# A change to a kernel

A Trainium2 kernel in raw Bass. Each change is traced through the code before it is run; then its result is given, and at the end why.

## The inputs

From the reference program:

~~~python
kernel_name = 'mk_seq_postln_d2_jaxref_r8_99eb1a'
~~~

The reference program's inputs, by name, type and shape:

~~~text
L0_attn_x: float32 [2, 1024, 128]
L0_attn_Wq: float32 [512, 128]
L0_attn_Wk: float32 [512, 128]
L0_attn_Wv: float32 [1024, 128]
L0_attn_Wg: float32 [1024, 128]
L0_attn_Wo: float32 [128, 1024]
L0_attn_gn_weight: float32 [1024]
L0_attn_gn_bias: float32 [1024]
L0_ffn_norm1_w: float32 [128]
L0_ffn_norm2_w: float32 [128]
L0_ffn_Wq: float32 [128, 128]
L0_ffn_Wdkv: float32 [64, 128]
L0_ffn_Wuk: float32 [128, 64]
L0_ffn_Wuv: float32 [128, 64]
L0_ffn_Wo: float32 [128, 128]
L0_ffn_ln_g: float32 [64]
L0_ffn_ln_b: float32 [64]
L0_ffn_gate_w: float32 [4, 128]
L0_ffn_gate_b: float32 [4]
L0_ffn_W1: float32 [4, 512, 128]
L0_ffn_b1: float32 [4, 512]
L0_ffn_W2: float32 [4, 128, 512]
L0_ffn_b2: float32 [4, 128]
L1_attn_Wq: float32 [128, 128]
L1_attn_bq: float32 [128]
L1_attn_Wk: float32 [128, 128]
L1_attn_bk: float32 [128]
L1_attn_Wv: float32 [128, 128]
L1_attn_bv: float32 [128]
L1_attn_Wo: float32 [128, 128]
L1_ffn_weight: float32 [128, 128]
~~~

## The kernel

This version passes the check below. Parts that the changes do not touch are left out, as marked.

~~~python
from contextlib import ExitStack
from itertools import accumulate
import concourse.bass as bass
from concourse import mybir
import numpy as np
F32 = mybir.dt.float32
BF16 = mybir.dt.bfloat16
I32 = mybir.dt.int32
U32 = mybir.dt.uint32
ALU = mybir.AluOpType
ACT = mybir.ActivationFunctionType
AX = mybir.AxisListType
P = 128
B, T = 2, 1024
NT = T // P
NTILE = B * NT
RH, RD, RV = 8, 64, 128
AH, AD = 16, 8
HG = 4
NG = AH // HG
NS = 3
VW = 32
KV = 64
NE, HID = 4, 512
EM = HID // P
PARTS = 3
HALF = 64
Q_OF, K_OF = (0, 0, 0, 1, 1, 1, 2), (0, 1, 2, 0, 1, 2, 0)
NPROD = len(Q_OF)
SROWS = NPROD * AD
# ... lines 31 to 35 left out
QSCALE = AD ** -0.5
C = 512
QT = C // P
MAXIMA = HG * QT
O_LAG, N_LAG, Y_LAG = 2, 4, 6
SORTED = NT + NE - 1
W1S = 4
# ... lines 43 to 47 left out
def constants():
# ... lines 49 to 82 left out
    for k in range(2):
        step = HALF * k + lane[:, None] + 1
# ... lines 85 to 94 left out
    k_rows, q_rows = np.ones((EROWS - SROWS, 2, T), dtype=f), np.zeros((2, 2, 2, C), dtype=f)
    k_rows[PARTS:] = 0
    k_rows[PARTS, :, T - 1], k_rows[PARTS + 1, :, 0] = NEG, NEG
# ... lines 98 to 103 stand in the diff
    return w.reshape(AH, 2, AD // 2, -1)[:, ::-1].reshape(AH * AD, -1)
def layout(x):
# ... lines 106 to 130 left out
    w2 = a["L0_ffn_W2"].reshape(NE, P, EM, P)
# ... lines 132 to 141 left out
        self.tensor, self.words, self.at, self.most = tensor, words, 0, 0
    def tile(self, *shape, dtype=F32, rows=P):
        n = int(np.prod(shape))
        words = n if dtype != BF16 else (n + 1) // 2
        a = self.tensor[0:rows, self.at:self.at + words]
        self.at += words
        self.most = max(self.most, self.at)
        assert self.at <= self.words, (self.at, self.words)
        if dtype != F32:
            a = a.bitcast(dtype)
        if len(shape) == 1:
            return a
        names = " ".join("abcde"[:len(shape)])
        sizes = {k: s for k, s in zip("abcde", shape)}
        return a.rearrange(f"p ({names}) -> p {names}", **sizes)
def build(nc, d, out, phases=5):
    ctx = ExitStack()
    with ctx:
        words = 52000
        A = Arena(ctx.enter_context(nc.sbuf_tensor("arena", [P, words], F32)), words)
        PS = ctx.enter_context(nc.psum_tensor("banks", [P, 8, 512], F32))
        def sem(name):
            return ctx.enter_context(nc.semaphore(name))
        def bank(b):
            return PS[:, b, :]
        def pair(q):
# ... lines 168 to 175 stand in the diff
        identb = masks[:, 9, :]
        stats = A.tile(NTILE, 6)
# ... lines 178 to 182 left out
        xss, xrr = A.tile(NTILE), A.tile(NTILE)
        U = A.tile(NTILE, P)
# ... lines 185 to 204 left out
        on = A.tile(RH, P)
# ... lines 206 to 209 left out
        A.at = common_end
        Qs = [A.tile(2, 2, C, dtype=BF16) for _ in range(NS)]
        Ks = [A.tile(2, T, dtype=BF16) for _ in range(NS)]
        tw, twp, twn = A.tile(P), A.tile(P), A.tile(P)
        tsum, tsc, thalf = A.tile(1), A.tile(1), A.tile(1)
        ones = A.tile(P)
# ... lines 216 to 225 stand in the diff
        On = A.tile(NT, P)
        OT = A.tile(T)
        pick_at = A.at
# ... lines 229 to 235 stand in the diff
        lvar, lrs, ltmp = A.tile(NT), A.tile(NT), A.tile(NT)
        at = A.at
        A.at = turned_at
        hn_, hT = [A.tile(4, P) for _ in range(2)], [A.tile(C) for _ in range(2)]
        rot1, rot2 = ([A.tile(C) for _ in range(2)] for _ in range(2))
        assert A.at <= turned_at + PROBS * HG * C
        A.at = max(at, retention_end)
        latent_at = A.at
        wq2, wuk2 = A.tile(2, P), A.tile(2, P, rows=KV)
        wdkv, wuv = A.tile(KV), A.tile(P, rows=KV)
        norms, lnp = A.tile(2), A.tile(2, rows=KV)
        lst, lmv = A.tile(NT, 6), A.tile(NT, 2)
        latent_end = A.at
        wout = A.tile(P)
        table_at = A.at
# ... lines 251 to 269 stand in the diff
        hotb = A.tile(NT + 1, NE, dtype=BF16)
        rank, over, need, start = A.tile(NT, NE), A.tile(NE, NT), A.tile(NE), A.tile(NE)
        slot_f, slot_i = A.tile(NT), A.tile(NT, dtype=U32)
        past, whose = A.tile(SORTED + 1, NE - 1), A.tile(SORTED + 1)
        A.at += -A.at % 4
# ... lines 275 to 287 stand in the diff
        dve_step, pool_step, act_step = sem("dve_step"), sem("pool_step"), sem("act_step")
        xT_done, xT_copied = sem("xT_done"), sem("xT_copied")
# ... lines 290 to 303 left out
        e_normed, xs_cleared = sem("e_normed"), sem("sorted_rows_cleared")
        t_abs, t_ones, t_quant = sem("t_abs"), sem("t_ones"), sem("t_quant")
        t_rstd, t_normed, t_odd = sem("t_rstd"), sem("t_normed"), sem("t_odd")
        load2, x_ready, x_squared = sem("load_latent"), sem("x_ready"), sem("x_squared")
        counts = {}
        def chain(eng, s):
            def link(ins):
                counts[s.name] = counts.get(s.name, 0) + 1
                ins.then_inc(s, 1)
                eng.wait_ge(s, counts[s.name])
# ... lines 314 to 317 left out
        def rsqrt(eng, link, y, v, tmp, fused=True):
# ... lines 319 to 342 left out
        def spread(a, n, w):
            return a.unsqueeze(2).to_broadcast([P, n, w])
# ... lines 345 to 351 left out
        def layer_norm(dve, link, eps, lo=0, hi=NTILE):
# ... lines 353 to 370 left out
        def _(sp):
            sp.dma_start(ident, d["c_ident"]).then_inc(load["x_first"], 16)
# ... lines 373 to 384 left out
            sp.dma_start(wo, d["r_wo"]).then_inc(load["wo"], 16)
            sp.dma_start(gn, d["r_gn"]).then_inc(load["wo"], 16)
# ... lines 387 to 396 stand in the diff
                e.wait_ge(s, n)
        @block.tensor
        def _(pe):
# ... lines 400 to 650 left out
        load_gate, load_picks = sem("load_gate"), sem("load_picks")
# ... lines 652 to 660 left out
        padded = sem("padded")
        stack = [sem(f"stack_loaded_{k}") for k in range(NS)]
        stack_late = [sem(f"late_queries_loaded_{k}") for k in range(NS)]
        mrow = [sem(f"max_rows_loaded_{k}") for k in range(2)]
        ones_loaded = sem("ones_loaded")
        ring_full, ring_dve, ring_act = sem("ring_full"), sem("ring_used_by_dve"), sem("ring_used_by_act")
        score_done, exp_done, av_done = sem("score_done"), sem("exp_done"), sem("av_done")
        o_copied, mx_ready, m_split = sem("o_copied"), sem("mx_ready"), sem("m_split")
# ... lines 669 to 675 stand in the diff
        MS = 2 * BLOCKS
        RING = (4, 6)
        SCORES, AV_BANK = 3, 3
# ... lines 679 to 685 stand in the diff
        def first_unit(m):
            return sum(tiles(k) for k in range(m))
# ... lines 688 to 701 left out
            return max(u - LEADS[1], CROSS - 7 + NT // 2)
# ... lines 703 to 722 stand in the diff
            for u in range(NU):
                scans.setdefault(scanned(u), []).append(u)
            for m in range(MS):
                end = first_unit(m + 1)
# ... lines 727 to 741 left out
            for s in range(min(scans), NU + Y_LAG + 2):
                pairs = [("A", (u, x)) for u in scans.get(s, []) for x in range(2)]
                for x in range(2):
                    if 0 <= s < NU:
                        seq.append(("S", (s, x)))
                    seq += pairs[x * len(pairs) // 2:(x + 1) * len(pairs) // 2]
                    if 0 < s <= NU:
                        seq.append(("V", (s - 1, x)))
# ... lines 750 to 756 stand in the diff
        by_act = list(accumulate(int(e[0] in BY_ACT or e[0] in BY_BOTH) for e in ring))
        def emptied(eng, r):
            if ring[r][0] not in BY_ACT:
                eng.wait_ge(ring_dve, by_dve[r])
            if ring[r][0] in BY_ACT or ring[r][0] in BY_BOTH:
                eng.wait_ge(ring_act, by_act[r])
        def taken(eng, kind, k):
            emptied(eng, place[kind, k])
        def parted(eng, kind, m):
            eng.wait_ge(pj[kind], B * 2 + m + 1)
# ... lines 767 to 770 left out
        def attention():
            def ring_bank(r):
                return RING[r % len(RING)]
            @block.sync
            def _(sp):
                def store_parts(l, b):
                    for c in range(2):
                        cols = slice(c * C, (c + 1) * C)
# ... lines 779 to 792 left out
                def load_stack(n, part):
# ... lines 794 to 796 left out
                    if n > 1:
                        at = LOAD_AT.get(n, (0, 8) if l else (4, 7))
                        sp.wait_ge(score_done, HG * max(first_unit(2 * (n - 2)) + at[part], 1))
                    for r in range(2):
                        rows, odd = slice(HALF * r, HALF * r + SROWS), slice(g * HG + r, (g + 1) * HG, 2)
                        q_rows = q_dram[l, b].rearrange("(h d) i t -> (d i) h t", d=AD)[:, odd, :]
                        k_rows = k_dram[l, b].rearrange("(h d) i t -> (d i) h t", d=AD)[:, odd, :]
                        if part == 0:
                            sp.dma_start(Ks[k][rows], k_rows).then_inc(stack[k], 16)
                        else:
                            sp.dma_start(Qs[k][rows, 0], q_rows[:, :, 0:C]).then_inc(stack[k], 16)
                    if part == 1:
                        for r in range(2):
                            rows, odd = slice(HALF * r, HALF * r + SROWS), slice(g * HG + r, (g + 1) * HG, 2)
# ... lines 811 to 825 stand in the diff
                        whose_i[0:1, 0, :], (mybir.EngineType.SP,), min_val=0, max_val=(NE - 1) * HID,
                        skip_runtime_bounds_check_because="a count of at most 3 of 3 comparisons, times 512")
                    return values
                def load_w1(b, i, steer):
                    z = b * SORTED + i
# ... lines 831 to 845 stand in the diff
                def route(b, paced):
                    steer = load_steer(b)
                    for i in range(W1S):
# ... lines 849 to 863 stand in the diff
                sp.dma_start(bv, d["a_bv"].to_broadcast([P, P])).then_inc(load4, 16)
                load_all(5)
# ... lines 866 to 871 stand in the diff
                load_picks_of(1)
                load_all(10)
                taken(sp, "Y", (1, 1))
# ... lines 875 to 880 stand in the diff
                sp.wait_ge(score_done, scored(MS - 3))
                sp.dma_start(tw, d["t_w"]).then_inc(load5, 16)
            @block.gpsimd
            def _(pool):
# ... lines 885 to 897 stand in the diff
                        for i in range(PARTS):
                            rows = Qs[n % NS][SROWS + i:SROWS + i + HALF + 1:HALF, c].rearrange("r x (j q) -> r (x j) q", q=P)
                            g_.dma_start(rows, nmp[k % 2][:, i, :]).then_inc(mrow[k % 2], 16)
                    elif kind == "norm":
                        t = slice(k * NT, (k + 1) * NT)
# ... lines 903 to 909 stand in the diff
                        for t in range(NT):
                            g_.indirect_dma_start(xs_dram[k], bass.IndirectOffsetOnAxis(slot_i[:, t:t + 1], 0),
                                                  hn[:, t, :], None).then_inc(e_sorted[k], 16)
# ... lines 913 to 931 stand in the diff
                        t = slice(k * NT, (k + 1) * NT)
                        pool.wait_ge(x_statted, 2 * (k + 1))
                        link(g_.tensor_scalar(rstd[:, t], mv[:, t, 1], 1e-5, None, ALU.add))
                        root_of(g_, link, newt[:, 1, t], rstd[:, t], newt[:, 0, t]).then_inc(x_rooted, 1)
                    elif kind == "k_rem":
# ... lines 937 to 939 left out
                        g_.tensor_tensor(rem[1][k % 2], kq[1][k % 2], parts[1][k % 2][:, 0, :],
                                         ALU.subtract).then_inc(pj["k_rem"], 1)
                    elif kind == "k_part2":
                        parted(pool, "k_part1", k)
                        g_.tensor_tensor(parts[1][k % 2][:, 2, :], rem[1][k % 2], parts[1][k % 2][:, 1, :],
                                         ALU.subtract).then_inc(pj["k_part2"], 1)
# ... lines 946 to 948 left out
            def _(pe):
# ... lines 950 to 952 left out
                steer = [None] * B
                why = "a count of at most 3 of 3 comparisons, times 512"
                for kind, k in order():
                    if kind in RINGED:
                        r = place[kind, k]
                        bk = bank(ring_bank(r))
# ... lines 959 to 992 left out
                    elif kind == "S":
# ... lines 994 to 1006 left out
                        for par in range(2):
                            rows = slice(HALF * par, HALF * par + bottom)
# ... lines 1009 to 1013 left out
                        for z in range(2 * diag):
                            for par in range(2):
                                rows = slice(HALF * par, HALF * (par + 1))
# ... lines 1017 to 1020 left out
                    elif kind == "V":
# ... lines 1022 to 1025 left out
                        if x == 0:
                            pe.wait_ge(exp_done, HG * (u + 1))
                            if kt == 0:
# ... lines 1029 to 1035 stand in the diff
                        for h in range(HG if o < end else 0):
                            ins = nc.tensor.matmul(PS[h * VW:(h + 1) * VW, AV_BANK, o:end], V[:, b, kt, HG * g + h, :],
                                                   Pr[u % PROBS][:, h, o:end],
# ... lines 1039 to 1041 left out
                    elif kind == "O":
# ... lines 1043 to 1045 left out
                        ins.then_inc(ring_full, 1)
                    elif kind == "N":
# ... lines 1048 to 1051 left out
                        ins.then_inc(ring_full, 1)
                    elif kind == "Y":
# ... lines 1054 to 1057 left out
                        for t in range(QT):
                            ins = nc.tensor.matmul(bk[:, t * P:(t + 1) * P], OT[:, c * C + t * P:c * C + (t + 1) * P],
                                                   wout, start=True, stop=True)
                        ins.then_inc(ring_full, 1)
                    elif kind == "H":
# ... lines 1063 to 1072 stand in the diff
                            ins = nc.tensor.matmul(bk[:, t * NE:(t + 1) * NE], h2T[:, t * P:(t + 1) * P],
                                                   gate, start=True, stop=True)
                        ins.then_inc(ring_full, 1)
                    elif kind == "C":
# ... lines 1077 to 1085 left out
                        ins.then_inc(ring_full, 1)
                    elif kind == "x":
# ... lines 1088 to 1094 stand in the diff
                        if i == 0:
                            pe.wait_ge(e_steered, b + 1)
                            _, steer[b] = nc.values_load_multi_w_load_instructions(
                                whose_i[0:1, 0, :], (mybir.EngineType.PE,), min_val=0, max_val=(NE - 1) * HID,
                                skip_runtime_bounds_check_because=why)
                        u = b * SORTED + i
                        pe.wait_ge(load_w1s[u % W1S], 16 * (u // W1S + 1))
                        taken(pe, "x", (b, i // 4))
# ... lines 1103 to 1120 stand in the diff
                    elif kind in ("k", "q"):
                        pe.wait_ge(load4, 48)
                        taken(pe, "D", k)
                        nc.tensor.matmul(bk, wqkv[:, "qk".index(kind), :], hT1[k % 2], start=True, stop=True) \
                          .then_inc(ring_full, 1)
                    elif kind == "v":
# ... lines 1127 to 1130 left out
                        ins.then_inc(ring_full, 1)
                    elif kind == "W":
                        pe.wait_ge(t_abs, 1)
                        pe.wait_ge(t_ones, 1)
                        nc.tensor.matmul(bk[:, 0:1], ones, tsum, start=True, stop=True).then_inc(ring_full, 1)
# ... lines 1136 to 1148 left out
            def _(act):
                link = chain(act, act_step)
                s_ = nc.scalar
                for kind, k in order():
# ... lines 1153 to 1167 left out
                    elif kind == "V":
                        u, x = k
                        m, kt = us[u]
                        if x == 1 and kt == tiles(m) - 1:
                            act.wait_ge(av_done, u + 1)
                            if m >= 2:
                                act.wait_ge(ring_full, place["O", m - 2] + 1)
                            s_.activation(osb[:, m % 2, :], bank(AV_BANK), ACT.Copy).then_inc(o_copied, 1)
                    elif kind == "square":
                        b, q = k
                        taken(act, "Y", (b, q // 2))
                        for i in range(b * NT + 2 * q, b * NT + 2 * q + 2):
                            ins = s_.activation(sq, U[:, i, :], ACT.Square, accum_out=xss[:, i:i + 1])
                            if i % 2 == 0:
# ... lines 1182 to 1191 stand in the diff
                        b, g = k
# ... lines 1193 to 1199 stand in the diff
                        r = place[kind, k]
                        act.wait_ge(ring_full, r + 1)
# ... lines 1202 to 1208 stand in the diff
                        r = place[kind, k]
                        act.wait_ge(ring_full, r + 1)
                        if k >= 2:
                            parted(act, "k_rem", k - 2)
                        s_.activation(kq[1][k % 2], bank(ring_bank(r)), ACT.Identity, bias=bqk[:, 1:2]) \
                          .then_inc(ring_act, 1)
                    elif kind in ("k_part0", "q_part0"):
# ... lines 1216 to 1218 left out
                        s_.activation(parts[w][k % 2][:, 0, :], kq[w][k % 2], ACT.Copy).then_inc(pj[kind], 1)
# ... lines 1220 to 1224 left out
            def _(dve):
                v_ = nc.vector
                link = chain(dve, dve_step)
                steer = [None] * B
                for kind, k in order():
                    if kind in RINGED and kind not in BY_ACT:
                        r = place[kind, k]
                        bk = bank(ring_bank(r))
                        dve.wait_ge(ring_full, r + 1)
                    if kind == "A":
# ... lines 1235 to 1240 left out
                        v_.tensor_reduce(of, two_banks, AX.X, ALU.max).then_inc(ring_dve, 1)
                        if x == HG // 2 - 1 and j == tiles(m) - 1:
                            taken(dve, "A", k)
                            one, two = (mx[m % 2][:, kc, :] for kc in range(2))
# ... lines 1245 to 1258 stand in the diff
                        o4 = bk.rearrange("p (t h e) -> p t h e", t=QT, h=HG)
                        link(v_.reciprocal(rden, o4[:, :, :, AD]))
                        dst = On[:, QT * c:QT * (c + 1), HG * AD * g:HG * AD * (g + 1)]
                        v_.tensor_tensor(dst.rearrange("p t (h e) -> p t h e", h=HG), o4[:, :, :, 0:AD],
                                         rden.unsqueeze(3).to_broadcast([P, QT, HG, AD]),
                                         ALU.mult).then_inc(ring_dve, 1)
                        taken(dve, "O", k)
                    elif kind == "N":
                        b, c = k
                        v_.tensor_copy(OT[:, c * C:(c + 1) * C], bk).then_inc(ring_dve, 1)
                    elif kind == "Y":
                        b, c = k
                        t = slice(b % B * NT + QT * c, b % B * NT + QT * (c + 1))
# ... lines 1272 to 1278 stand in the diff
                        v_.memset(hotb[:, NT:, :], 0.0)
                        v_.memset(start[:, 0:1], 0.0)
# ... lines 1281 to 1322 left out
                    elif kind == "h":
                        b, i = k
# ... lines 1325 to 1331 stand in the diff
                        b, i = k
                        if i == 0:
                            dve.wait_ge(e_steered, b + 1)
# ... lines 1335 to 1341 stand in the diff
                        dve.wait_ge(x_summed, 2 * b + c + 1)
                        for i in range(b * NT + QT * c, b * NT + QT * (c + 1)):
                            ins = v_.bn_stats(stats[:, i, :], X[:, i, :])
                        link(ins)
                        for i in range(b * NT + QT * c, b * NT + QT * (c + 1)):
# ... lines 1347 to 1354 stand in the diff
                    elif kind == "D":
                        v_.tensor_copy(hT1[k % 2], bk).then_inc(ring_dve, 1)
                    elif kind == "q":
                        if k >= 2:
                            parted(dve, "q_part0", k - 2)
                        v_.tensor_scalar(kq[0][k % 2], bk, bqk[:, 0:1], QSCALE, ALU.add, ALU.mult).then_inc(ring_dve, 1)
                    elif kind == "q_rem":
# ... lines 1362 to 1364 left out
                        v_.tensor_tensor(rem[0][k % 2], kq[0][k % 2], parts[0][k % 2][:, 0, :],
                                         ALU.subtract).then_inc(pj["q_rem"], 1)
# ... lines 1367 to 1459 left out
        def pad_values(pool):
            pads = V[:, :, :, :, AD:VW].rearrange("p b t h e -> p (b t h) e")
            nc.gpsimd.memset(pads[:, :, 0:1], 1.0)
            nc.gpsimd.memset(pads[:, :, 1:VW - AD], 0.0).then_inc(padded, 1)
        def latent_projections():
            @block.sync
            def _(sp):
                load_ones(sp)
            @block.gpsimd
            def _(pool):
                g_ = nc.gpsimd
                wait, made = projector(pool)
                pad_values(pool)
                for kind, m in schedule():
# ... lines 1474 to 1479 left out
                    elif kind == "k_rem":
                        first_rest(g_, wait, made, 1, m)
                    elif kind == "k_part2":
                        third_part(g_, wait, made, 1, m)
# ... lines 1484 to 1490 stand in the diff
                        wait("normed", m)
# ... lines 1492 to 1527 left out
            def _(act):
# ... lines 1529 to 1535 stand in the diff
                        squares_of_x(act, link, m)
# ... lines 1537 to 1540 left out
                    elif kind == "lat_copied":
                        wait("lat_turned", m)
                        wait("v_made", m - 2)
                        made(s_.activation(latT[c], bank(7)[0:KV, :], ACT.Identity, scale=lnp[:, 0:1],
                                           bias=lnp[:, 1:2]), kind)
                    elif kind == "v_kept":
                        wait("v_made", m)
                        act.wait_ge(padded, 1)
# ... lines 1549 to 1555 left out
            def _(dve):
# ... lines 1557 to 1563 stand in the diff
                        layer_norm(dve, link, 1e-5, NT, NTILE).then_inc(x_ready, 1)
                        dve.wait_ge(x_ready, B)
# ... lines 1566 to 1591 left out
                    elif kind in ("q_rot_done", "k_rot_done"):
                        w = "qk".index(kind[0])
                        x = "qk"[w]
                        scale = 1.0 if w else QSCALE
                        wait(x + "_made", m)
                        wait(x + "_full", m - 1)
                        cols = slice(c * C, (c + 1) * C)
# ... lines 1599 to 1640 left out
~~~

## The check

Each version is built for the chip and then run in the instruction-level simulator with its race detector on. The run must end, and the outputs must be finite and agree with the reference within bounds. A version can fail by a data race, a semaphore race, a deadlock, NaN or inf, wrong values, a read of memory that it has not written, or a refusal by the build. The simulator fills memory that was never written with NaN and refuses most reads of bytes that still belong to an earlier tile.

## Change 1, to the kernel above

~~~diff
--- before.py
+++ after.py
@@ -98,6 +98,10 @@
     q_rows[0, 0, :, 0], q_rows[1, 1, :, C - 1] = 1, 1
     c["c_krows"] = as_bf16(k_rows.reshape(EROWS - SROWS, 2 * T))
     c["c_qrows"] = as_bf16(q_rows.reshape(2, 2 * T))
+    pads = np.zeros((SORTED * P, P + 1), dtype=np.uint32)
+    pads[:, P] = T + np.arange(SORTED * P) % P
+    c["c_pads"] = pads.view(f)
+    c["c_token"] = np.arange(T, dtype=np.uint32).reshape(NT, P).T.copy().view(f)
     c["c_steps"] = np.concatenate([P * np.arange(NT), np.arange(SORTED + 1)]).astype(f)[None, :]
     return c
 def swap_halves(w):
@@ -168,8 +172,8 @@
             return PS[:, 2 * q:2 * q + 2, :].rearrange("p b n -> p (b n)")
         q_dram = nc.dram_tensor("q_products", [2, B, P, NPROD, T], BF16, kind="Internal").ap()
         k_dram = nc.dram_tensor("k_products", [2, B, P, NPROD, T], BF16, kind="Internal").ap()
-        xs_dram = [nc.dram_tensor(f"sorted_rows_{b}", [SORTED * P, P], F32, kind="Internal").ap() for b in range(B)]
-        ys_dram = [nc.dram_tensor(f"expert_rows_{b}", [SORTED * P, P], F32, kind="Internal").ap() for b in range(B)]
+        xs_dram = [nc.dram_tensor(f"sorted_rows_{b}", [SORTED * P, P + 1], F32, kind="Internal").ap() for b in range(B)]
+        ys_dram = [nc.dram_tensor(f"expert_rows_{b}", [T + P, P], F32, kind="Internal").ap() for b in range(B)]
         X = A.tile(NTILE, P)
         ident = A.tile(P)
         masks = A.tile(12, P, dtype=BF16)
@@ -216,10 +220,9 @@
         t_xT = A.tile(NTILE, P)
         turned_at = A.at
         Pr = [A.tile(HG, C) for _ in range(PROBS)]
-        value_at = A.at
         V = A.tile(B, NT, AH, VW)
         mx = [A.tile(2, MAXIMA) for _ in range(2)]
-        nm1 = A.tile(P, rows=MAXIMA)
+        nm1, nm2 = A.tile(P, rows=MAXIMA), A.tile(P, rows=MAXIMA)
         nmp = [A.tile(PARTS, P, dtype=BF16, rows=MAXIMA) for _ in range(2)]
         osb = A.tile(2, 512)
         rden = A.tile(NT // 2, HG)
@@ -229,7 +232,6 @@
         kq = [[A.tile(C) for _ in range(2)] for _ in range(2)]
         hn_at = A.at
         rem = [[A.tile(C) for _ in range(2)] for _ in range(2)]
-        b2_at = A.at
         parts = [[A.tile(PARTS, C, dtype=BF16) for _ in range(2)] for _ in range(2)]
         lat = osb[:, 0, :].rearrange("p (t e) -> p t e", e=KV)
         latT = [On[0:KV, 4 * c:4 * c + 4, :].rearrange("p t e -> p (t e)") for c in range(2)]
@@ -251,19 +253,17 @@
         tab_cos, tab_sin = A.tile(T), A.tile(T)
         A.at = table_at
         w1 = [A.tile(HID) for _ in range(W1S)]
+        xs, hsT, hid = A.tile(SORTED, P + 1), A.tile(SORTED * P), [A.tile(HID) for _ in range(2)]
+        hn = A.tile(NT, P + 1)
+        yg_at = A.at
+        h2T = A.tile(T)
+        A.at = yg_at
+        yg = A.tile(NT, P)
+        b2, w2, token = A.tile(NE * P), A.tile(NE * EM, P), A.tile(NT)
         A.at = latent_at
         wqkv, bqk, bv = A.tile(3, P), A.tile(2), A.tile(P)
         gate, enorm = A.tile(NE), A.tile(2)
         assert A.at <= latent_end
-        A.at = hn_at
-        hn = A.tile(NT, P)
-        yg_at = A.at
-        h2T = A.tile(T)
-        A.at = yg_at
-        yg = A.tile(NT, P)
-        A.at = b2_at
-        b2, w2 = A.tile(NE * P), A.tile(NE * EM, P)
-        assert A.at <= b2_at + 4 * (PARTS * C // 2)
         A.at = pick_at
         b1, gateb, steps = A.tile(NE * EM), A.tile(NE), A.tile(NT + SORTED + 1)
         logit, hot, top, left = A.tile(NT, NE), A.tile(NT, NE), A.tile(NT), A.tile(NT)
@@ -275,13 +275,6 @@
         whose_i = A.tile(2, SORTED + 1, dtype=I32)
         b1_of, pick1 = A.tile(SORTED + 1, EM), A.tile(SORTED + 1, EM)
         assert A.at <= hn_at
-        xs, hsT, hid = [], [], []
-        for b in range(B):
-            A.at = value_at + b * NT * AH * VW
-            xs.append(A.tile(SORTED, P))
-            hsT.append(A.tile(SORTED * P))
-            hid.append([A.tile(HID) for _ in range(2)])
-            assert A.at <= value_at + (b + 1) * NT * AH * VW
         hT1 = [OT[:, c * C:(c + 1) * C] for c in range(2)]
         phase_end = sem("phase_end")
         load = {k: sem("load_" + k) for k in ("x_first", "x", "qk", "rest", "gv", "wo", "mask")}
@@ -387,10 +380,11 @@
             sp.dma_start(masks.rearrange("p m q -> p (m q)").bitcast(F32), d["c_mask"].rearrange("p m q -> p (m q)")) \
               .then_inc(load["mask"], 16)
             for t, name in ((tab_cos, "c_kcos"), (tab_sin, "c_ksin"), (wq2, "k_wq"), (wdkv, "k_wdkv"),
-                            (wuk2, "k_wuk"), (wuv, "k_wuv"), (wout, "k_wo"), (norms, "k_norm"), (lnp, "k_ln")):
+                            (wuk2, "k_wuk"), (wuv, "k_wuv"), (wout, "k_wo"), (norms, "k_norm"), (lnp, "k_ln"),
+                            (token, "c_token")):
                 sp.dma_start(t, d[name]).then_inc(load2, 16)
             for b in range(B):
-                sp.dma_start(xs_dram[b], d["x"][0:SORTED * P, :]).then_inc(xs_cleared, 16)
+                sp.dma_start(xs_dram[b], d["c_pads"]).then_inc(xs_cleared, 16)
             barrier(sp, 1)
         def ready(e, s, n):
             if n >= 1:
@@ -669,7 +663,7 @@
         e_picked, e_placed, e_steered, e_biased = (sem("e_" + k) for k in ("picked", "placed", "steered", "biased"))
         e_sorted = [sem(f"e_sorted_{b}") for b in range(B)]
         xs_loaded = [sem(f"sorted_loaded_{b}") for b in range(B)]
-        ys_stored = [sem(f"expert_rows_stored_{b}") for b in range(B)]
+        ys_put = [sem(f"expert_rows_put_{b}") for b in range(B)]
         ys_back = [sem(f"expert_rows_back_{h}") for h in range(2)]
         x_summed, x_statted, x_rooted, x1_ready = (sem("x_" + k) for k in ("summed", "statted", "rooted", "scaled"))
         BLOCKS = 2 * B * NG
@@ -679,7 +673,6 @@
         STACK_DMAS, LATE_DMAS = 4, 2
         LOAD_AT = {7: (0, 3), 10: (1, 4), 11: (9, 12)}
         LEADS = (11, 12)
-        BACK_AT = (18, 17)
         GROUPS = [range(4 * g, min(4 * g + 4, SORTED)) for g in range((SORTED + 3) // 4)]
         def tiles(m):
             return QT if m < BLOCKS and m % 2 == 0 else NT
@@ -703,20 +696,23 @@
         def experts_of(b):
             z = first_unit(2 * NG * (b + 1)) + 1 + Y_LAG
             one, two = 2 * b, 2 * b + 1
+            pace, end = ((4, 22), (2, 26))[b]
             at = [(-7, ("square", (b, 0))), (-6, ("square", (b, 1))), (0, ("square", (b, 2))), (1, ("square", (b, 3))),
                   (1, ("norm", b)), (4, ("H", (b, 0))), (4, ("H", (b, 1))), (5, ("G", b)),
-                  (7, ("C", b)), (7, ("sort", b)), (8, ("steer", b)), (9, ("bias", b)), (9, ("base", b)),
-                  (14, ("x", (b, 0))), (14, ("x", (b, 1))), (15, ("x", (b, 2)))]
+                  (7, ("C", b)), (7, ("sort", b)), (8, ("steer", b)), (9, ("bias", b)), (9, ("base", b))]
+            at += [(14 + g * 4 // pace, ("x", (b, g))) for g in range(len(GROUPS))]
             for i in range(SORTED + 1):
-                step = 15 + min(i, SORTED - 1) // 4
+                step = 15 + min(i, SORTED - 1) // pace
                 at += [(step, ("h", (b, i)))] * (i < SORTED) + [(step, ("y", (b, i - 1)))] * (i > 0)
-            at += [(BACK_AT[b], ("back", b)), (22, ("sum", b)), (23, ("stat", (b, 0))), (24, ("stat", (b, 1))),
-                   (24, ("root", b)), (25, ("scale", b)), (26, ("D", one)), (26, ("D", two)),
-                   (26, ("k", one)), (26, ("q", one)), (26, ("k_part0", one)), (26, ("k_rem", one)), (26, ("q_part0", one)),
-                   (27, ("k", two)), (27, ("q", two)), (27, ("q_rem", one)), (27, ("k_part1", one)), (27, ("k_part2", one)),
-                   (27, ("q_part1", one)), (27, ("q_part2", one)), (27, ("k_part0", two)), (27, ("k_rem", two)),
-                   (28, ("q_part0", two)), (28, ("q_rem", two)), (28, ("k_part1", two)), (28, ("k_part2", two)),
-                   (28, ("q_part1", two)), (28, ("q_part2", two)), (29, ("v", one)), (30, ("v", two))]
+                at += [(step + 1, ("put", (b, i - 1)))] * (i > 0)
+            at += [(end, ("sum", b)), (end + 1, ("stat", (b, 0))), (end + 2, ("stat", (b, 1))), (end + 2, ("root", b))]
+            at += [(end + 3 + d, e) for d, e in (
+                (0, ("scale", one)), (1, ("scale", two)), (1, ("D", one)), (1, ("D", two)),
+                (1, ("k", one)), (1, ("q", one)), (1, ("k_part0", one)), (1, ("k_rem", one)), (1, ("q_part0", one)),
+                (2, ("k", two)), (2, ("q", two)), (2, ("q_rem", one)), (2, ("k_part1", one)), (2, ("k_part2", one)),
+                (2, ("q_part1", one)), (2, ("q_part2", one)), (2, ("k_part0", two)), (2, ("k_rem", two)),
+                (3, ("q_part0", two)), (3, ("q_rem", two)), (3, ("k_part1", two)), (3, ("k_part2", two)),
+                (3, ("q_part1", two)), (3, ("q_part2", two)), (4, ("v", one)), (5, ("v", two)))]
             return [(z + d, e) for d, e in at]
         def order():
             after, scans = {}, {}
@@ -750,7 +746,7 @@
                 seq += after.get(s, [])
             return seq + [("L", 3), ("T", 3), ("R", 2), ("P", 3), ("R", 3)]
         RINGED = "A M O N Y W T P H G C x h y D k q v".split()
-        BY_ACT, BY_BOTH = "H x k".split(), "h"
+        BY_ACT, BY_BOTH = "M H x k".split(), "h"
         ring = [e for e in order() if e[0] in RINGED]
         place = {e: r for r, e in enumerate(ring)}
         by_dve = list(accumulate(int(e[0] not in BY_ACT) for e in ring))
@@ -811,15 +807,14 @@
                             q_rows = q_dram[l, b].rearrange("(h d) i t -> (d i) h t", d=AD)[:, odd, :]
                             sp.dma_start(Qs[k][rows, 1], q_rows[:, :, C:T]).then_inc(stack_late[k], 16)
                 def load_picks_of(b):
-                    sp.dma_start(b2, d["e_b2"].to_broadcast([P, NE * P])) \
-                      .then_inc(load_picks, 16)
                     sp.dma_start(gateb, d["e_gateb"].to_broadcast([P, NE])).then_inc(load_picks, 16)
                     sp.dma_start(steps, d["c_steps"].to_broadcast([P, NT + SORTED + 1])).then_inc(load_picks, 16)
                     sp.dma_start(b1, d["e_b1"]).then_inc(load_picks, 16)
-                    sp.dma_start(w2, d["e_w2"]).then_inc(load_picks, 16)
                 def load_sorted(b):
                     sp.wait_ge(e_sorted[b], 16 * NT)
-                    sp.dma_start(xs[b], xs_dram[b].rearrange("(i p) o -> p i o", p=P)).then_inc(xs_loaded[b], 16)
+                    if b:
+                        sp.wait_ge(ys_put[b - 1], 16 * SORTED)
+                    sp.dma_start(xs, xs_dram[b].rearrange("(i p) o -> p i o", p=P)).then_inc(xs_loaded[b], 16)
                 def load_steer(b):
                     sp.wait_ge(e_steered, b + 1)
                     _, values = nc.values_load_multi_w_load_instructions(
@@ -831,15 +826,13 @@
                     if z >= W1S:
                         sp.wait_ge(ring_full, place["h", divmod(z - W1S, SORTED)] + 1)
                     sp.dma_start(w1[z % W1S], d["e_w1"][:, bass.ds(steer[i], HID)]).then_inc(load_w1s[z % W1S], 16)
-                def store_rows(b, steer):
-                    back = ys_dram[b].rearrange("(i p) o -> p i o", p=P)
-                    for g in GROUPS:
-                        for i in g:
-                            if i + W1S < SORTED:
-                                load_w1(b, i + W1S, steer)
-                        t = slice(g[0], g[-1] + 1)
-                        taken(sp, "y", (b, g[-1]))
-                        sp.dma_start(back[:, t, :], xs[b][:, t, :]).then_inc(ys_stored[b], 16)
+                def fetch_rows(b):
+                    sp.wait_ge(ys_put[b], 16 * SORTED)
+                    sp.wait_ge(x_summed, 2 * b)
+                    rows = ys_dram[b][0:T].rearrange("(t p) o -> p t o", p=P)
+                    for c in range(2):
+                        t = slice(QT * c, QT * (c + 1))
+                        sp.dma_start(yg[:, t, :], rows[:, t, :]).then_inc(ys_back[c], 16)
                 def load_all(n):
                     load_stack(n, 0)
                     load_stack(n, 1)
@@ -849,15 +842,17 @@
                         sp.wait_ge(score_done, HG * (paced + i))
                         load_w1(b, i, steer)
                     load_sorted(b)
-                    store_rows(b, steer)
+                    for i in range(W1S, SORTED):
+                        load_w1(b, i, steer)
                 store_parts(0, 0)
                 for n in range(NG):
                     load_all(n)
                 store_parts(0, 1)
                 load_all(4)
                 sp.wait_ge(pj["v_kept"], 4)
-                for t, src in ((gate, d["e_gate"]), (enorm, d["k_norm"])):
+                for t, src in ((gate, d["e_gate"]), (enorm, d["k_norm"]), (w2, d["e_w2"])):
                     sp.dma_start(t, src).then_inc(load_gate, 16)
+                sp.dma_start(b2, d["e_b2"].to_broadcast([P, NE * P])).then_inc(load_gate, 16)
                 load_picks_of(0)
                 for t, name in ((wqkv, "a_wqkv"), (bqk, "a_bqk")):
                     sp.dma_start(t, d[name]).then_inc(load4, 16)
@@ -866,6 +861,7 @@
                 load_all(6)
                 load_all(7)
                 route(0, first_unit(10) + 3)
+                fetch_rows(0)
                 store_parts(1, 0)
                 load_all(8)
                 load_all(9)
@@ -875,6 +871,7 @@
                 sp.dma_start(wout, d["a_wo"]).then_inc(load4, 16)
                 route(1, first_unit(17) + 8)
                 load_all(11)
+                fetch_rows(1)
                 store_parts(1, 1)
                 for n in range(3 * NG, 4 * NG):
                     load_all(n)
@@ -885,13 +882,18 @@
                 g_ = nc.gpsimd
                 link = chain(pool, pool_step)
                 link(g_.memset(epst[:, 1:2], -0.5))
+                pool.wait_ge(load2, 160)
+                link(g_.tensor_copy(hn[:, :, P].bitcast(U32), token.bitcast(U32)))
                 for kind, k in order():
                     if kind == "M":
                         n, c = divmod(k, 2)
                         part = [nmp[k % 2][:, i, :] for i in range(PARTS)]
                         taken(pool, "M", k)
-                        link(g_.tensor_copy(part[1], nm1))
-                        g_.tensor_tensor(part[2], nm1, part[1], ALU.subtract).then_inc(m_split, 1)
+                        ready(pool, mrow[k % 2], PARTS * 16 * (k // 2))
+                        link(g_.tensor_copy(part[0], nm1))
+                        link(g_.tensor_tensor(nm2, nm1, part[0], ALU.subtract))
+                        link(g_.tensor_copy(part[1], nm2))
+                        g_.tensor_tensor(part[2], nm2, part[1], ALU.subtract).then_inc(m_split, 1)
                         pool.wait_ge(m_split, k + 1)
                         if n >= NS:
                             pool.wait_ge(score_done, scored(k - 2 * NS))
@@ -903,7 +905,8 @@
                         pool.wait_ge(u_squared, 4 * (k + 1))
                         link(g_.tensor_scalar(xss[:, t], xss[:, t], 1.0 / P, 1e-6, ALU.mult, ALU.add))
                         link(root_of(g_, link, xrr[:, t], xss[:, t], newt[:, 0, t]))
-                        g_.tensor_tensor(hn, U[:, t, :], spread(xrr[:, t], NT, P), ALU.mult).then_inc(e_normed, 1)
+                        g_.tensor_tensor(hn[:, :, 0:P], U[:, t, :], spread(xrr[:, t], NT, P), ALU.mult) \
+                          .then_inc(e_normed, 1)
                     elif kind == "sort":
                         pool.wait_ge(e_placed, k + 1)
                         pool.wait_ge(xs_cleared, 16 * B)
@@ -913,19 +916,15 @@
                     elif kind == "base":
                         t = slice(k * NT, (k + 1) * NT)
                         link(g_.tensor_tensor(U[:, t, :], X[:, t, :], U[:, t, :], ALU.add))
-                    elif kind == "back":
-                        pool.wait_ge(ys_stored[k], 16 * len(GROUPS))
-                        for t in range(NT):
-                            g_.indirect_dma_start(yg[:, t, :], None, ys_dram[k],
-                                                  bass.IndirectOffsetOnAxis(slot_i[:, t:t + 1], 0)) \
-                              .then_inc(ys_back[t // QT], 16)
-                        pads = V[:, k, :, :, AD:VW].rearrange("p t h e -> p (t h) e")
-                        g_.memset(pads[:, :, 0:1], 1.0)
-                        g_.memset(pads[:, :, 1:VW - AD], 0.0).then_inc(padded, 1)
+                    elif kind == "put":
+                        b, i = k
+                        taken(pool, "y", k)
+                        g_.indirect_dma_start(ys_dram[b], bass.IndirectOffsetOnAxis(xs[:, i, P:].bitcast(U32), 0),
+                                              xs[:, i, 0:P], None).then_inc(ys_put[b], 16)
                     elif kind == "sum":
                         for c in range(2):
                             t = slice(k * NT + QT * c, k * NT + QT * (c + 1))
-                            pool.wait_ge(ys_back[c], 16 * QT * (k + 1))
+                            pool.wait_ge(ys_back[c], 16 * (k + 1))
                             g_.tensor_tensor(X[:, t, :], U[:, t, :], yg[:, QT * c:QT * (c + 1), :], ALU.add) \
                               .then_inc(x_summed, 1)
                     elif kind == "root":
@@ -1029,7 +1028,6 @@
                                 ready(pe, o_copied, m)
                                 if m >= BLOCKS and g == 0:
                                     taken(pe, "v", 2 * b + 1)
-                                    pe.wait_ge(padded, b + 2)
                         lo, hi = queries(m, kt)
                         o = max(lo - c * C, x * C // 2)
                         end = (x + 1) * C // 2
@@ -1063,10 +1061,10 @@
                         b, c = k
                         pe.wait_ge(e_normed, b + 1)
                         for t in range(QT):
-                            ins = nc.tensor.transpose(bk[:, t * P:(t + 1) * P], hn[:, QT * c + t, :], ident)
+                            ins = nc.tensor.transpose(bk[:, t * P:(t + 1) * P], hn[:, QT * c + t, 0:P], ident)
                         ins.then_inc(ring_full, 1)
                     elif kind == "G":
-                        pe.wait_ge(load_gate, 32)
+                        pe.wait_ge(load_gate, 64)
                         taken(pe, "H", (k, 0))
                         taken(pe, "H", (k, 1))
                         for t in range(NT):
@@ -1088,7 +1086,7 @@
                         b, g = k
                         pe.wait_ge(xs_loaded[b], 16)
                         for o, i in enumerate(GROUPS[g]):
-                            ins = nc.tensor.transpose(bk[:, o * P:(o + 1) * P], xs[b][:, i, :], ident)
+                            ins = nc.tensor.transpose(bk[:, o * P:(o + 1) * P], xs[:, i, 0:P], ident)
                         ins.then_inc(ring_full, 1)
                     elif kind == "h":
                         b, i = k
@@ -1103,18 +1101,18 @@
                         for z in range(EM):
                             half = bank(ring_bank(r) + z // 2)
                             ins = nc.tensor.matmul(half[:, z * P:(z + 1) * P], w1[u % W1S][:, z * P:(z + 1) * P],
-                                                   hsT[b][:, i * P:(i + 1) * P], start=True, stop=True)
+                                                   hsT[:, i * P:(i + 1) * P], start=True, stop=True)
                         ins.then_inc(ring_full, 1)
                     elif kind == "y":
                         b, i = k
                         taken(pe, "h", k)
                         for z in range(EM):
-                            ins = nc.tensor.matmul(bk[:, 0:P], hid[b][i % 2][:, z * P:(z + 1) * P],
+                            ins = nc.tensor.matmul(bk[:, 0:P], hid[i % 2][:, z * P:(z + 1) * P],
                                                    w2.rearrange("p m o -> p (m o)")[:, bass.ds(steer[b][i] + z * P, P)],
                                                    start=z == 0, stop=z == EM - 1)
                         ins.then_inc(ring_full, 1)
                     elif kind == "D":
-                        pe.wait_ge(x1_ready, k // 2 + 1)
+                        pe.wait_ge(x1_ready, k + 1)
                         for t in range(QT):
                             ins = nc.tensor.transpose(bk[:, t * P:(t + 1) * P], X[:, QT * k + t, :], ident)
                         ins.then_inc(ring_full, 1)
@@ -1182,10 +1180,15 @@
                                 link(ins)
                         ins.then_inc(u_squared, 1)
                         act.wait_ge(u_squared, 4 * b + q + 1)
+                    elif kind == "M":
+                        r = place[kind, k]
+                        act.wait_ge(ring_full, r + 1)
+                        ready(act, m_split, k)
+                        s_.activation(nm1, bank(ring_bank(r))[0:MAXIMA, 0:P], ACT.Copy, scale=-1.0).then_inc(ring_act, 1)
                     elif kind == "H":
                         r = place[kind, k]
                         act.wait_ge(ring_full, r + 1)
-                        act.wait_ge(load_gate, 32)
+                        act.wait_ge(load_gate, 64)
                         s_.activation(h2T[:, k[1] * C:(k[1] + 1) * C], bank(ring_bank(r)), ACT.Copy,
                                       scale=enorm[:, 1:2]).then_inc(ring_act, 1)
                     elif kind == "x":
@@ -1193,7 +1196,7 @@
                         r = place[kind, k]
                         act.wait_ge(ring_full, r + 1)
                         w = len(GROUPS[g]) * P
-                        s_.activation(hsT[b][:, g * C:g * C + w], bank(ring_bank(r))[:, 0:w], ACT.Copy,
+                        s_.activation(hsT[:, g * C:g * C + w], bank(ring_bank(r))[:, 0:w], ACT.Copy,
                                       scale=enorm[:, 1:2]).then_inc(ring_act, 1)
                     elif kind == "h":
                         b, i = k
@@ -1202,7 +1205,7 @@
                         act.wait_ge(e_biased, b + 1)
                         for z in range(EM // 2):
                             cols = slice(z * P, (z + 1) * P)
-                            ins = s_.activation(hid[b][i % 2][:, cols], bank(ring_bank(r))[:, cols], ACT.Relu,
+                            ins = s_.activation(hid[i % 2][:, cols], bank(ring_bank(r))[:, cols], ACT.Relu,
                                                 bias=b1_of[:, i, z:z + 1])
                         ins.then_inc(ring_act, 1)
                     elif kind == "k":
@@ -1245,14 +1248,6 @@
                             if tiles(m) == QT:
                                 two = one
                             v_.tensor_tensor(one, one, two, ALU.max).then_inc(mx_ready, 1)
-                    elif kind == "M":
-                        ready(dve, mrow[k % 2], PARTS * 16 * (k // 2))
-                        row = bk[0:MAXIMA, 0:P]
-                        part = [nmp[k % 2][:, i, :] for i in range(PARTS)]
-                        link(v_.tensor_scalar(part[0], row, -1.0, None, ALU.mult))
-                        ready(dve, m_split, k)
-                        v_.scalar_tensor_tensor(out=nm1, in0=row, scalar=-1.0, in1=part[0],
-                                                op0=ALU.mult, op1=ALU.subtract).then_inc(ring_dve, 1)
                     elif kind == "O":
                         n, c = divmod(k, 2)
                         g = n % NG
@@ -1272,7 +1267,7 @@
                         y = bk.rearrange("p (t e) -> p t e", t=QT)
                         v_.tensor_tensor((U if b < B else X)[:, t, :], y, X[:, t, :], ALU.add).then_inc(ring_dve, 1)
                     elif kind == "G":
-                        dve.wait_ge(load_picks, 80 * (k + 1))
+                        dve.wait_ge(load_picks, 48 * (k + 1))
                         v_.tensor_tensor(logit, bk[:, 0:NT * NE].rearrange("p (i e) -> p i e", e=NE),
                                          gateb.unsqueeze(1).to_broadcast([P, NT, NE]), ALU.add).then_inc(ring_dve, 1)
                         taken(dve, "G", k)
@@ -1325,7 +1320,7 @@
                         dve.wait_ge(e_biased, b + 1)
                         for z in range(EM // 2, EM):
                             cols = slice(z * P, (z + 1) * P)
-                            ins = v_.tensor_scalar(hid[b][i % 2][:, cols], bank(ring_bank(r) + 1)[:, cols], b1_of[:, i, z:z + 1], 0.0,
+                            ins = v_.tensor_scalar(hid[i % 2][:, cols], bank(ring_bank(r) + 1)[:, cols], b1_of[:, i, z:z + 1], 0.0,
                                                    ALU.add, ALU.max)
                         ins.then_inc(ring_dve, 1)
                     elif kind == "y":
@@ -1335,7 +1330,7 @@
                             _, steer[b] = nc.values_load_multi_w_load_instructions(
                                 whose_i[0:1, 1, :], (mybir.EngineType.DVE,), min_val=0, max_val=(NE - 1) * P,
                                 skip_runtime_bounds_check_because="a count of at most 3 of 3 comparisons, times 128")
-                        v_.tensor_tensor(xs[b][:, i, :], bk[:, 0:P], b2[:, bass.ds(steer[b][i], P)],
+                        v_.tensor_tensor(xs[:, i, 0:P], bk[:, 0:P], b2[:, bass.ds(steer[b][i], P)],
                                          ALU.add).then_inc(ring_dve, 1)
                     elif kind == "stat":
                         b, c = k
@@ -1347,8 +1342,8 @@
                             ins = v_.bn_aggr(mv[:, i, :], stats[:, i, :])
                         ins.then_inc(x_statted, 1)
                     elif kind == "scale":
-                        dve.wait_ge(x_rooted, k + 1)
-                        for i in range(k * NT, (k + 1) * NT):
+                        dve.wait_ge(x_rooted, k // 2 + 1)
+                        for i in range(k * QT, (k + 1) * QT):
                             ins = v_.tensor_scalar(X[:, i, :], X[:, i, :], mv[:, i, 0:1], newt[:, 1, i:i + 1],
                                                    ALU.subtract, ALU.mult)
                         ins.then_inc(x1_ready, 1)
@@ -1484,7 +1479,7 @@
             @block.tensor
             def _(pe):
                 wait, made = projector(pe)
-                pe.wait_ge(load2, 144)
+                pe.wait_ge(load2, 160)
                 for kind, m in schedule():
                     c = m % 2
                     if kind == "turned":
@@ -1529,7 +1524,7 @@
                 s_ = nc.scalar
                 wait, made = projector(act)
                 link = chain(act, act_step)
-                act.wait_ge(load2, 144)
+                act.wait_ge(load2, 160)
                 for kind, m in schedule():
                     c = m % 2
                     if kind == "x_squared":
@@ -1557,7 +1552,7 @@
                 v_ = nc.vector
                 wait, made = projector(dve)
                 link = chain(dve, dve_step)
-                dve.wait_ge(load2, 144)
+                dve.wait_ge(load2, 160)
                 for kind, m in schedule():
                     b, c = divmod(m, 2)
                     if kind == "x_normed":
~~~

### Trace

1. Hunks, in order.
 - Constants: adds `c_pads` [1408,129] with column 128 = 1024 + row%128, and `c_token` [128,8].
 - DRAM: `xs_dram` rows grow to 129 words; `ys_dram` becomes [1152,128].
 - Arena: adds `nm2`; moves `xs`, `hsT`, `hid`, `hn`, `h2T`/`yg`, `b2`, `w2` behind `w1`; adds `token`; `xs`, `hsT`, `hid` become single sets.
 - Start loads: `load2` gets a tenth DMA; `xs_dram` is filled from `c_pads`.
 - Semaphores: `ys_stored` becomes `ys_put`; `BACK_AT` goes.
 - Schedule: `put` replaces `back`; `pace, end` are (4,22) and (2,26); `scale` is per half batch.
 - `M` moves from DVE to ACT, with its splitting on Pool.
 - SP: `b2`/`w2` load once under `load_gate`; `fetch_rows` replaces `store_rows`.
 - Pool: writes the token column; `put` scatters; the `back` gather and pad memsets go.
 - PE, ACT, DVE: new counts and buffer names; the PE `padded` wait goes.

2. Counts. `load2`: nine DMAs gave 144, ten give 160, as all waits say. `load_gate`: `gate`, `enorm`, `w2`, `b2` give 64. `load_picks`: three per batch give 48(k+1). `ys_put[b]`: 11 scatters, 16*SORTED. `ys_back[c]`: one DMA per batch, 16(k+1). `x1_ready`: scale k gives k+1, and `D` k waits k+1. All agree.

3. Space. From `table_at`: w1 2048, xs 1419, hsT 1408, hid 1024, hn 1032, yg 1024, b2 512, w2 2048, token 8 = 10523 words. The tables take 2048, so only `w1` overlays them. `PROBS` and lines 178 to 209 are left out, so the total against 52000 cannot be formed. `token`, loaded during the start loads, lies past both tables and past `retention_end`.

4. Token path. Pool waits `load2` 160, then copies `token` into `hn[:, :, P]` as U32. Values reach 1023, so fp32 conversion would still be exact. `link` waits on that copy, and `norm` writes only columns 0:P. Each sort scatter carries 129 words into a 129-word row. Sort waits `xs_cleared` 32, so real rows overwrite pads. Column 128 of `xs` is then a token below 1024 or a pad index 1024..1151, all inside 1152 rows.

5. Does every fetched row get written? Each token occupies one sorted slot, so the 11 puts cover rows 0..1023 once. `fetch_rows` reads only `[0:T]` after 176 on `ys_put[b]`. Yes.

6. Do scatters repeat a destination? Within one put, pad lane p goes to T+p, so rows are unique, as the Trainium skill's DMA page requires. Across puts, two partly filled expert tiles both hold a pad on lane 127, and both write row 1151. Put i+1 waits only `taken(pool, "y", k)`, not put i's completion. The DMA page says one queue does not order two DMAs' writes. The final bytes of row 1151 are therefore unordered, but no instruction reads rows 1024..1151, so values are safe. Whether the detector resolves indirect rows finely enough to report this is not visible. The sort scatters into one tensor are likewise not ordered with each other, but their real rows differ. This stays a risk.

7. `M` on ACT. ACT waits `ring_full`, then `ready(act, m_split, k)`, so Pool has finished reading `nm1` for k-1. Pool's `taken(pool, "M", k)` now resolves to `ring_act` through `BY_ACT`; `by_dve` drops the same entries. Pool links part0, nm2 and part1 before the final subtraction. `mrow[k%2]` at 48*(k//2) guards `nmp`: k=0 gives 0, k=2 gives 48, k=4 gives 96. ACT reads PSUM and writes fp32 SBUF; Pool touches SBUF only. Does DVE lose protection of `mx`? A later `A` waits a higher `ring_full`, and PE matmuls complete in order, so the earlier M transpose has ended.

8. Batch 0 schedule. `first_unit(8)` is 48, z = 55. Sort 62, steer 63; x groups 69, 70, 71; h 0..3 at 70, h 8..10 at 72; the last put at 73; sum at 77. SP issues the first four w1 loads paced from 63 to 66, loads `xs` after `e_sorted`, then w1 4..10 waiting on h 0..6. Fetch follows, then `store_parts(1, 0)`. Every wait points to an earlier event.

9. Batch 1 schedule. z = 103; steer 111, pacing 112..115. x groups at 117, 119, 121; h 4 at 120, h 8 at 122, h 10 at 123; the last put at 124; sum 129; D 133; v 136 and 137. `load_all(11)` waits for units 121 and 124, and `fetch_rows(1)` follows it. These precede sum at 129, so no cycle appears. Could the later D damage `OT`, which holds `hT1`? Layer-one N for the first batch comes only after its first-half group, whose blocks end at 152, so the reads by v at 137 are earlier. Next-batch stacks for n=12 are first scored at 160 and scanned about 148, after the parts near 135.

10. Single buffers. `load_sorted(1)` waits all `ys_put[0]`, covering both scatter source and index. `hsT` for batch 1 is written after `ring_full` for x, which follows every batch-0 h on PE. `hid` slots are read by y(0,9) and y(0,10), before h(1,0) and h(1,1) can raise `ring_full`. In-place y(i) follows its group's x transpose.

11. `hn` for batch 1: could sort 0 still be reading it? Pool's put waited for y; PE's x waited `xs_loaded`; SP issued that load after `e_sorted[0]` = 128. Closed. `yg`/`h2T`: fetch follows puts, hence PE's G and C; fetch 1 waits `x_summed` 2. ACT's H of batch 1 follows k of batch 0, whose D depends on the sum through `x1_ready`.

12. Removed waits. `b2` on DVE: PE waits `load_gate` 64 before G, and DVE waits G's `ring_full`. The pad columns of `V` were rewritten because `xs` overlaid `V`; that overlay is gone and `pad_values` wrote them once. The `v` writes are partly left out, but the buffer's pad columns now have no new writer in the printed diff.

13. Scale. k=2 covers tiles 8..11, with `x_rooted` 2; D 2 transposes those four. k=3 covers 12..15. The halves match.

14. Weighing. No certain fault was found. The riskiest new access is the scatter to shared pad rows: values close because `ys_dram[b][0:T]` excludes them, while detector treatment remains possible trouble. Second is the unformed space total. The forecast is a pass.

Verdict before the run: it passes the check (chance of passing: 72 in 100).

### Result

The version failed with a data race.

~~~text
RaceCondition: Single-core race (core 0)
WRITE(expert_rows_0) without proper synchronization with prior op WRITE(expert_rows_0) that updates expert_rows_put_0 to 32, but this WRITE only waited on expert_rows_put_0 >= 0. Both are SDMA packets (numbered per (queue, engine) ring, over the whole run, in the order their producers registered them): prior is packet #48 on SWDGE queue 0 (qPoolDynamic) engine 8; current is packet #51 on SWDGE queue 0 (qPoolDynamic) engine 8: same ring (engine 8), but no packet from #48 up to (not including) #51 carries DMB or WB, and a bit on the later packet itself orders nothing before it. Remedy: DMB or WB [cut]
Prior Instruction I-4100 :  PL DMACopy out=[dt.float32@expert_rows_0_set:[[128, 1152], [1, 128]]] in=[dt.float32@arena_set+42434:[[52000, 128], [1, 128]], dt.uint32@arena_set+42562:[[52000, 128], [1, 1]], R[Pool_last_index_4098]] queue=qPoolDynamic mode=Copy oob_is_err=True cce_op=AluOpType.bypass single_packet=False ant_dge_precooked=False  update:S[expert_rows_put_0]+=16
Current Instruction I-4112 :  PL DMACopy out=[dt.float32@expert_rows_0_set:[[128, 1152], [1, 128]]] in=[dt.float32@arena_set+42821:[[52000, 128], [1, 128]], dt.uint32@arena_set+42949:[[52000, 128], [1, 1]], R[Pool_last_index_4110]] queue=qPoolDynamic mode=Copy oob_is_err=True cce_op=AluOpType.bypass single_packet=False ant_dge_precooked=False  update:S[expert_rows_put_0]+=16
~~~

## Trying a fix

Step 6 found this race. The offsets 42434 and 42821 lie 387 = 3 * 129 words apart; the count of 32 makes the earlier put i=1, hence the later i=4. Both write the shared pad rows. Giving every pad slot its own row removes the overlap.

~~~diff
--- before.py
+++ after.py
@@ -100,5 +100,5 @@
     c["c_qrows"] = as_bf16(q_rows.reshape(2, 2 * T))
     pads = np.zeros((SORTED * P, P + 1), dtype=np.uint32)
-    pads[:, P] = T + np.arange(SORTED * P) % P
+    pads[:, P] = T + np.arange(SORTED * P)
     c["c_pads"] = pads.view(f)
     c["c_token"] = np.arange(T, dtype=np.uint32).reshape(NT, P).T.copy().view(f)
@@ -174,5 +174,5 @@
         k_dram = nc.dram_tensor("k_products", [2, B, P, NPROD, T], BF16, kind="Internal").ap()
         xs_dram = [nc.dram_tensor(f"sorted_rows_{b}", [SORTED * P, P + 1], F32, kind="Internal").ap() for b in range(B)]
-        ys_dram = [nc.dram_tensor(f"expert_rows_{b}", [T + P, P], F32, kind="Internal").ap() for b in range(B)]
+        ys_dram = [nc.dram_tensor(f"expert_rows_{b}", [T + SORTED * P, P], F32, kind="Internal").ap() for b in range(B)]
         X = A.tile(NTILE, P)
         ident = A.tile(P)
~~~

Pad slot r now names row 1024 + r, at most 2431, inside the 2432 rows. Tokens stay below 1024 and differ, so no two puts of a batch share a row, and both batches are mended. No wait, count or arena word changes; only DRAM grows. The fetch still reads rows 0..1023. The remaining risk is a second fault that the first stop hid, in the moved buffers or in batch 1. Chance of passing: 80 in 100.

The patched version passed the check.

The pass confirms that separate pad rows close the race, with both printed lines serving both batches. The scatters stay free to overlap, since no wait was added, so the patch cures the fault and keeps all that the change set out to do. It gives up 1280 further rows of DRAM in each `ys_dram` tensor. The two lines were tested only together, and the patched version was not run on a chip.

## Why change 1 failed

The rule is in the message and on the DMA page of the Trainium skill: one ring or queue does not order two DMAs' writes. Before the change, `store_rows` wrote each group's rows by plain slices of `back`, which never overlapped.

On a chip the pad row's final bytes would be uncertain, but `fetch_rows` reads only `ys_dram[b][0:T]`, and each real token has one slot. By the code no output depends on the race.

The trace in hindsight. Step 6 found the collision, then let "no instruction reads rows 1024..1151" settle the values and left the detector's treatment as "not visible". Step 14 turned that into a pass and wrote "No certain fault was found".

The assumption was that unread bytes, or indirect rows, might escape the race check. The check's own wording counts a data race as a way to fail, with no exception for bytes that nobody reads. `ys_put` is waited on only by SP, in `fetch_rows` and `load_sorted`, for all 11 puts, so nothing orders one put after another. Shared lanes were certain: 1408 slots for 1024 tokens leave 384 pads, and `% P` gives them only 128 rows.

The recounted numbers of the other steps hold: 10523 words, z = 55 and 103, and the semaphore totals. The trace named the unformed space total as a second risk; the patched version leaves the arena unchanged and builds, so it is no fault.

To carry over. When a change splits a scatter into several DMAs with dummy rows for padding, check that dummy destinations are distinct across all DMAs in flight as well as within each one. Rows that nobody reads still count as a write-write race in this check.
